# A change to a kernel

A Trainium2 kernel in raw Bass. Each change is traced through the code before it is run; then its result is given, and at the end why.

## The inputs

From the reference program:

~~~python
kernel_name = 'mk_xattn_ffn_d2_seqx_r8_c8d6c7'
~~~

The reference program's inputs, by name, type and shape:

~~~text
x: float32 [8, 256, 128]
ctx_1024: float32 [8, 64, 128]
mask_Bx1x1xS2_ik0: int32 [8, 1, 1, 64]
mask_1x1xSxS2_ik0: int32 [1, 1, 256, 64]
L0_xattn_Wq: float32 [128, 128]
L0_xattn_Wk: float32 [128, 128]
L0_xattn_Wv: float32 [128, 128]
L0_xattn_Wp: float32 [128, 128]
L0_xattn_bp: float32 [128]
L0_ffn_Wg: float32 [128, 16]
L0_ffn_bg: float32 [16]
L0_ffn_bias: float32 [16]
L0_ffn_W1: float32 [16, 128, 256]
L0_ffn_b1: float32 [16, 256]
L0_ffn_W2: float32 [16, 256, 128]
L0_ffn_b2: float32 [16, 128]
L1_xattn_Wq: float32 [128, 128]
L1_xattn_bq: float32 [128]
L1_xattn_Wk: float32 [128, 128]
L1_xattn_bk: float32 [128]
L1_xattn_Wv: float32 [128, 128]
L1_xattn_bv: float32 [128]
L1_ffn_Wg: float32 [128, 8]
L1_ffn_W1: float32 [8, 128, 512]
L1_ffn_b1: float32 [8, 512]
L1_ffn_W2: float32 [8, 512, 128]
L1_ffn_b2: float32 [8, 128]
~~~

## The kernel

This version passes the check below. Parts that the changes do not touch are left out, as marked.

~~~python
from contextlib import ExitStack
import concourse.bass as bass
from concourse import mybir
ALU = mybir.AluOpType
ACT = mybir.ActivationFunctionType
AX = mybir.AxisListType
F32 = mybir.dt.float32
BF16 = mybir.dt.bfloat16
I32 = mybir.dt.int32
U32 = mybir.dt.uint32
P = 128
B, S, D = 8, 256, 128
S2 = 64
H, DH = 16, 8
TOK = B * S
NT = TOK // P
QT = S // P
NC = H // 2
SCALE = DH ** -0.5
EPS = 1e-5
Q_PART = [0, 0, 0, 1, 1, 2]
K_PART = [0, 1, 2, 0, 1, 0]
NP = len(Q_PART)
KR = NP * 2 * DH
# ... lines 25 to 29 left out
U = 8
# ... lines 31 to 38 left out
def tensors(nc, ctx):
    m = Named()
    def sb(name, shape, dt=F32):
        return ctx.enter_context(nc.sbuf_tensor(name, shape, dt))
    m.ident = sb("ident", [P, P])
    m.identb = sb("identb", [P, P], BF16)
# ... lines 45 to 47 left out
    m.sel = sb("sel", [80, NC, P], BF16)
    m.hmask = sb("hmask", [KR, 2])
# ... lines 50 to 55 left out
    m.vb = [sb(f"vb{L}", [P, B, NC, 32]) for L in (0, 1)]
    m.kst = sb("kst", [KR, B, NC, 2, S2], BF16)
# ... lines 58 to 77 left out
    m.krep = sb("krep", [KR, NC, B, S2], BF16)
    m.mi = sb("mi", [P, 2, S2], I32)
    m.mf = sb("mf", [P, 2, S2])
    m.pi = sb("pi", [S2, B], I32)
    m.pf = sb("pf", [S2, B])
    m.subT = sb("subT", [S2, S])
    m.live = sb("live", [P, B, S], BF16)
    m.mb = sb("mb", [S2, B, S], BF16)
    m.st = sb("st", [P, 2, 2, QT, 6])
    m.mv = sb("mv", [P, 2, 2, QT, 2])
    m.ve = sb("ve", [P, 2, 2, QT])
    m.ln = sb("ln", [P, 2, 2, QT])
    m.g = sb("g", [P, 2, 2, QT])
    m.t = sb("t", [P, 2, 2, QT])
    m.u = sb("u", [P, 2, 2, QT])
    m.rs = sb("rs", [P, 2, 2, QT])
    m.xn = sb("xn", [P, 2, QT, D])
    m.xnT = sb("xnT", [P, 2, S])
    m.qf = sb("qf", [P, 2, S])
    m.qr = sb("qr", [P, 2, S])
# ... lines 98 to 104 stand in the diff
    m.oT = sb("oT", [P, 2, 2, S])
    m.rec = sb("rec", [P, 2, 2 * NC, 2])
    m.att = sb("att", [P, 2, 2 * NC, 2, DH])
    m.attT = sb("attT", [P, 2, S])
    m.xl = sb("xl", [P, 2, 2, QT, ROW])
    m.xlT = sb("xlT", [P, 2, S])
    m.lg = sb("lg", [P, NT, E0N])
    m.v8 = sb("v8", [P, NT, 8])
    m.i8 = sb("i8", [P, NT, 8], U32)
    m.oh = sb("oh", [P, 2, QT, 2, E0N], BF16)
    m.s1 = sb("s1", [P, 2, 2, E0N], BF16)
    m.s2 = sb("s2", [P, 3, 2, E0N], BF16)
    m.rt = sb("rt", [P, 2, QT, 2, E0N])
    m.rk = sb("rk", [P, 2, QT, 2])
    m.rb = sb("rb", [P, 2, QT, 2])
    m.ro = sb("ro", [P, 2, QT, 2])
    m.slf = sb("slf", [P, 2, QT, 2])
# ... lines 122 to 139 left out
    m.xbT = sb("xbT", [P, 2, S])
    m.hb = sb("hb", [P, 2, F0])
    m.hT = sb("hT", [P, 2, 4 * S])
# ... lines 143 to 145 left out
    m.ps = [ctx.enter_context(nc.psum_tensor(f"ps{i}", [P, 512], F32)) for i in range(8)]
# ... lines 147 to 159 left out
def mixture_kernel(nc, a, out):
    with ExitStack() as ctx:
# ... lines 162 to 165 left out
        PA, PT_, PO, PM, PJ, PG = m.ps[0:2], m.ps[2:4], m.ps[4], m.ps[5], m.ps[6], m.ps[7]
        sem = Named()
        sem.in_q = ctx.enter_context(nc.semaphore("in_q"))
        sem.in_l1 = ctx.enter_context(nc.semaphore("in_l1"))
        sem.in_small = ctx.enter_context(nc.semaphore("in_small"))
        sem.zero_ok = ctx.enter_context(nc.semaphore("zero_ok"))
        sem.vb_ok = ctx.enter_context(nc.semaphore("vb_ok"))
        sem.sub_ok = ctx.enter_context(nc.semaphore("sub_ok"))
        sem.xp_ok = ctx.enter_context(nc.semaphore("xp_ok"))
        sem.mb_ok = ctx.enter_context(nc.semaphore("mb_ok"))
        sem.v0_ok = ctx.enter_context(nc.semaphore("v0_ok"))
        sem.mb0_ok = ctx.enter_context(nc.semaphore("mb0_ok"))
        sem.in_const = ctx.enter_context(nc.semaphore("in_const"))
        sem.in_ctx = ctx.enter_context(nc.semaphore("in_ctx"))
        sem.in_mask = ctx.enter_context(nc.semaphore("in_mask"))
        sem.in_ffn = ctx.enter_context(nc.semaphore("in_ffn"))
        sem.in_w1 = ctx.enter_context(nc.semaphore("in_w1"))
        sem.filled = ctx.enter_context(nc.semaphore("filled"))
        sem.v_step = ctx.enter_context(nc.semaphore("v_step"))
        sem.a_step = ctx.enter_context(nc.semaphore("a_step"))
        sem.g_step = ctx.enter_context(nc.semaphore("g_step"))
        sem.ctx_ps = ctx.enter_context(nc.semaphore("ctx_ps"))
        sem.ctx_ok = ctx.enter_context(nc.semaphore("ctx_ok"))
        sem.k_ps = ctx.enter_context(nc.semaphore("k_ps"))
        sem.k_split = ctx.enter_context(nc.semaphore("k_split"))
        sem.krep_in = ctx.enter_context(nc.semaphore("krep_in"))
        sem.kst_ok = ctx.enter_context(nc.semaphore("kst_ok"))
        sem.v_ps = ctx.enter_context(nc.semaphore("v_ps"))
        sem.v_ok = ctx.enter_context(nc.semaphore("v_ok"))
        sem.sub_ps = ctx.enter_context(nc.semaphore("sub_ps"))
        sem.keep_ok = ctx.enter_context(nc.semaphore("keep_ok"))
        sem.live_ps = ctx.enter_context(nc.semaphore("live_ps"))
        sem.live_ok = ctx.enter_context(nc.semaphore("live_ok"))
        sem.var1 = ctx.enter_context(nc.semaphore("var1"))
        sem.guess1 = ctx.enter_context(nc.semaphore("guess1"))
        sem.xn_ok = ctx.enter_context(nc.semaphore("xn_ok"))
        sem.xn_ps = ctx.enter_context(nc.semaphore("xn_ps"))
        sem.xnT_ok = ctx.enter_context(nc.semaphore("xnT_ok"))
        sem.q_ps = ctx.enter_context(nc.semaphore("q_ps"))
        sem.qf_ok = ctx.enter_context(nc.semaphore("qf_ok"))
        sem.qh_ok = ctx.enter_context(nc.semaphore("qh_ok"))
        sem.qr_ok = ctx.enter_context(nc.semaphore("qr_ok"))
        sem.qm_ok = ctx.enter_context(nc.semaphore("qm_ok"))
        sem.ql_ok = ctx.enter_context(nc.semaphore("ql_ok"))
        sem.a_ps = ctx.enter_context(nc.semaphore("a_ps"))
        sem.mx_ok = ctx.enter_context(nc.semaphore("mx_ok"))
        sem.mx_ps = ctx.enter_context(nc.semaphore("mx_ps"))
        sem.rm_ok = ctx.enter_context(nc.semaphore("rm_ok"))
        sem.t_ps = ctx.enter_context(nc.semaphore("t_ps"))
        sem.pT_ok = ctx.enter_context(nc.semaphore("pT_ok"))
        sem.o_ps = ctx.enter_context(nc.semaphore("o_ps"))
        sem.oT_ok = ctx.enter_context(nc.semaphore("oT_ok"))
        sem.on_ps = ctx.enter_context(nc.semaphore("on_ps"))
        sem.att_ok = ctx.enter_context(nc.semaphore("att_ok"))
        sem.at_ps = ctx.enter_context(nc.semaphore("at_ps"))
        sem.attT_ok = ctx.enter_context(nc.semaphore("attT_ok"))
        sem.pj_ps = ctx.enter_context(nc.semaphore("pj_ps"))
        sem.x1_ok = ctx.enter_context(nc.semaphore("x1_ok"))
        sem.var2 = ctx.enter_context(nc.semaphore("var2"))
        sem.guess2 = ctx.enter_context(nc.semaphore("guess2"))
        sem.xl_ok = ctx.enter_context(nc.semaphore("xl_ok"))
        sem.xl2_ok = ctx.enter_context(nc.semaphore("xl2_ok"))
        sem.xl_ps = ctx.enter_context(nc.semaphore("xl_ps"))
        sem.xlT_ok = ctx.enter_context(nc.semaphore("xlT_ok"))
        sem.lg_ps = ctx.enter_context(nc.semaphore("lg_ps"))
        sem.lg_ok = ctx.enter_context(nc.semaphore("lg_ok"))
        sem.oh_ok = ctx.enter_context(nc.semaphore("oh_ok"))
        sem.rank_ps = ctx.enter_context(nc.semaphore("rank_ps"))
        sem.slot_ok = ctx.enter_context(nc.semaphore("slot_ok"))
        sem.cnt_ps = ctx.enter_context(nc.semaphore("cnt_ps"))
        sem.gate_d = ctx.enter_context(nc.semaphore("gate_d"))
        sem.gate_e = ctx.enter_context(nc.semaphore("gate_e"))
        sem.gate_ok = ctx.enter_context(nc.semaphore("gate_ok"))
        sem.table_ok = ctx.enter_context(nc.semaphore("table_ok"))
        sem.pad_ok = ctx.enter_context(nc.semaphore("pad_ok"))
        sem.padded = ctx.enter_context(nc.semaphore("padded"))
        sem.mbc_ok = ctx.enter_context(nc.semaphore("mbc_ok"))
        sem.bx_ps = ctx.enter_context(nc.semaphore("bx_ps"))
        sem.bxT_ok = ctx.enter_context(nc.semaphore("bxT_ok"))
        sem.place_ok = ctx.enter_context(nc.semaphore("place_ok"))
        sem.bh_ps = ctx.enter_context(nc.semaphore("bh_ps"))
        sem.bw_ok = ctx.enter_context(nc.semaphore("bw_ok"))
        sem.bh_ok = ctx.enter_context(nc.semaphore("bh_ok"))
        sem.by_ps = ctx.enter_context(nc.semaphore("by_ps"))
        sem.by_ok = ctx.enter_context(nc.semaphore("by_ok"))
        sem.ex_ps = ctx.enter_context(nc.semaphore("ex_ps"))
        sem.exT_ok = ctx.enter_context(nc.semaphore("exT_ok"))
        sem.eh_ps = ctx.enter_context(nc.semaphore("eh_ps"))
        sem.ehT_ok = ctx.enter_context(nc.semaphore("ehT_ok"))
        sem.ey_ps = ctx.enter_context(nc.semaphore("ey_ps"))
        sem.ey_ok = ctx.enter_context(nc.semaphore("ey_ok"))
        sem.eb_in = ctx.enter_context(nc.semaphore("eb_in"))
        sem.xo_ok = ctx.enter_context(nc.semaphore("xo_ok"))
        sem.stored = ctx.enter_context(nc.semaphore("stored"))
# ... lines 260 to 266 stand in the diff
        EN = [E0N, E1N]
        block = ctx.enter_context(nc.Block())
        def wait(eng, which, value):
            if not isinstance(value, int) or value > 0:
                eng.wait_ge(which, value)
        def eight(engine, table, j, top):
# ... lines 273 to 279 stand in the diff
                        stage(L, i + lead, *more)
        def store(sp, b):
            sp.wait_ge(sem.xo_ok, b + 1)
            sp.dma_start(out.rearrange("b s d -> (b s) d")[b * S:(b + 1) * S, :].rearrange("(t p) d -> p t d", p=P),
                         m.x[:, 2 * b:2 * b + 2, :]).then_inc(sem.stored, 16)
        @block.sync
        def _(sp):
            for dst, src in ((m.ident[:], a["c_ident"]),
                             (m.ctxr[:], a["ctx_1024"].rearrange("b k d -> (b k) d").rearrange("(t p) d -> p t d", p=P)),
                             (wk[0][:], a["L0_xattn_Wk"]), (wv[0][:], a["L0_xattn_Wv"])):
                sp.dma_start(dst, src).then_inc(sem.in_ctx, 16)
            def load_x(g):
                sp.dma_start(m.x[:, 4 * g:4 * g + 4, :], a["x"].rearrange("b s d -> (b s) d")[2 * g * S:2 * (g + 1) * S, :]
                             .rearrange("(t p) d -> p t d", p=P)).then_inc(in_x[g], 16)
            load_x(0)
            sp.dma_start(wq[0][:], a["L0_xattn_Wq"]).then_inc(sem.in_q, 16)
            def ffn_weights(L, b):
                E, EE = slice(2 * b, 2 * b + 2), 2 * b
                for dst, src in ((m.w1_0[:, EE * F0:(EE + 2) * F0].rearrange("p (e f) -> p e f", e=2), a["L0_ffn_W1"][E].rearrange("e d f -> d e f")),
                                 (m.w2_0[:, 0, EE * D:(EE + 2) * D].rearrange("p (e d) -> p e d", e=2), a["L0_ffn_W2"][E, 0:P, :].rearrange("e f d -> f e d")),
                                 (m.w2_0[:, 1, EE * D:(EE + 2) * D].rearrange("p (e d) -> p e d", e=2), a["L0_ffn_W2"][E, P:2 * P, :].rearrange("e f d -> f e d")),
                                 (m.b2_0[:, EE * D:(EE + 2) * D], a["L0_ffn_b2"][E].rearrange("e d -> (e d)").partition_broadcast(P))):
                    sp.dma_start(dst, src).then_inc(sem.in_ffn, 16)
            def fill(L, b):
                if b == 0:
                    sp.wait_ge(sem.in_const, 16 * 8)
                    sp.wait_ge(sem.zero_ok, 1)
                    sp.dma_start(xs0[PAD0:PAD0 + P, :], m.padrow[:, 0:ROW]).then_inc(sem.filled, 16)
                sp.dma_start(xs1[b * REG1 + CAP:b * REG1 + 2 * CAP, :].rearrange("(p r) d -> p (r d)", r=2),
                             m.padrow[:]).then_inc(sem.filled, 16)
                if b % 2:
                    i = b // 2
                    sp.dma_start(ys[1][i * 1024:(i + 1) * 1024, :].rearrange("(p r) d -> p (r d)", r=8),
                                 m.zero).then_inc(sem.filled, 16)
            def k_rows(L):
                for i, part in enumerate(K_PART):
                    sp.wait_ge(sem.k_split, 3 * L + part + 1)
                    if i == 0 and L == 1:
                        sp.wait_ge(sem.kst_ok, 1)
                    sp.dma_start(m.krep[16 * i:16 * i + 16, :, :, :].rearrange("r c b k -> r c (b k)"),
                                 [m.kh, m.km, m.kl][part][:, :]).then_inc(sem.krep_in, 16)
            k_rows(0)
            load_x(1)
# ... lines 323 to 333 stand in the diff
                    for done in back[L]:
                        sp.wait_ge(done, 16 * (NB0 if L == 0 else 2 * E1N) // len(back[L]))
                if n >= 2:
                    sp.wait_ge(sem.mbc_ok, n - 1)
                for k in range(2):
# ... lines 339 to 351 stand in the diff
                sp.dma_start(xs0[bass.ds(r, P), :], m.padrow[:, 0:ROW]).then_inc(sem.padded, 16)
            sp.wait_ge(sem.table_ok, 1)
            for done in sent[0]:
                sp.wait_ge(done, 16 * NT)
            sp.wait_ge(sem.padded, 16 * E0N)
            sp.wait_ge(sem.filled, 16 * (1 + E1N + 4))
            def load_block(j, u, wait):
                if u == 0:
                    row[:] = eight(mybir.EngineType.SP, m.blk_r, j, PAD0)
                r = row[u]
                if wait is not None:
                    sp.wait_ge(sem.place_ok, wait)
                sp.dma_start(m.xb[:, u, :], xs0[bass.ds(r, P), :]).then_inc(xb_in[u], 16)
            row = []
# ... lines 366 to 383 stand in the diff
            for e in range(E1N):
                if e >= 4:
                    sp.wait_ge(back[1][e % 4], 32 * (e // 4))
                r = sp.value_load(m.blk_r[0:1, e:e + 1], min_val=0, max_val=E1N * REG1 - CAP)
                for h in range(2):
                    sp.dma_start(m.xb[:, 2 * (e % 4) + h, :], xs1[bass.ds(r + h * P, P), :]).then_inc(xb_in[e % 4], 16)
            for b in range(B):
                back_rows(1, b)
                if b >= 1:
                    store(sp, b - 1)
            store(sp, B - 1)
            sp.wait_ge(sem.stored, 16 * B)
        @block.tensor
        def _(pe):
            mm = pe.matmul
            pe.wait_ge(sem.in_ctx, 16 * 4)
            for t in range(4):
# ... lines 401 to 403 left out
            mm(PA[1][:, :], wk[0][:], m.ctxT[:]).then_inc(sem.k_ps, 1)
            for L in (0, 1):
                if L == 1:
                    pe.wait_ge(sem.in_l1, 16 * 6)
                for g in range(2):
                    if L == 1:
                        pe.wait_ge(sem.v_ok, g + 1)
                    for b in range(4):
                        i = mm(PT_[g][:, b * P:(b + 1) * P], m.ctxD[:, 4 * g + b, :], wv[L][:])
                    i.then_inc(sem.v_ps, 1)
            pe.wait_ge(sem.keep_ok, 1)
            for t in range(2):
                i = pe.transpose(PG[0:S2, t * P:(t + 1) * P], m.mf[:, t, :], m.ident[:])
            i.then_inc(sem.sub_ps, 1)
            def masks_and_keys():
                pe.wait_ge(sem.k_split, 1)
                pe.wait_ge(sem.keep_ok, 2)
                pe.wait_ge(sem.qr_ok, 1)
                for g in range(4):
                    mm([PA[0], PA[1], PO, PJ][g][:], m.onesb[0:S2, :], m.keep[:, 2 * g:2 * g + 2, :]).then_inc(sem.live_ps, 1)
                pe.wait_ge(sem.v_ok, 4)
# ... lines 425 to 439 stand in the diff
            def q_product(L, b):
                n = B * L + b
# ... lines 442 to 457 stand in the diff
                if L == 1:
# ... lines 459 to 474 stand in the diff
                if u == 0:
                    pe.wait_ge(sem.rm_ok, n + 1)
                if 4 * n + u >= 2:
                    pe.wait_ge(sem.pT_ok, 4 * n + u - 1)
# ... lines 479 to 485 stand in the diff
                n = B * L + b
                if n == 0 or n == B:
                    pe.wait_ge(sem.v_ok, 2 * L + 2)
                pe.wait_ge(sem.pT_ok, 4 * n + 4)
                if n >= 1:
                    pe.wait_ge(sem.att_ok, n)
                for c in range(NC):
                    r = 32 * (c % 4)
                    i = mm(PO[r:r + 32, (c // 4) * S:(c // 4 + 1) * S], vb[L][:, b, c, :], m.pT[:, c, :])
                i.then_inc(sem.o_ps, 1)
            def o_transpose(L, b):
                n = B * L + b
                pe.wait_ge(sem.oT_ok, n + 1)
                for t in range(QT):
                    for g in range(2):
                        i = pe.transpose(PO[:, (2 * t + g) * P:(2 * t + g + 1) * P], m.oT[:, n % 2, g, t * P:(t + 1) * P], m.ident[:])
# ... lines 502 to 533 stand in the diff
                i.then_inc(sem.lg_ps, 1)
# ... lines 535 to 540 stand in the diff
                mm(o[0], m.onesb[:], m.s2[:, (b + 2) % 3, :, 0:EN[L]], start=False, stop=True, skip_group_check=True)
                mm(o[1], m.upper[:], oh[1], start=False, stop=False, skip_group_check=True)
                mm(o[1], m.onesb[:], m.s1[:, n % 2, :, 0:EN[L]], start=False, stop=True, skip_group_check=True).then_inc(sem.rank_ps, 1)
            def counts(L):
# ... lines 545 to 563 stand in the diff
                    wait(pe, sem.bxT_ok, s - 1)
                    pe.wait_ge(xb_in[u], (s - u) * (16 // U) + 16)
                    pe.transpose(m.ps[u % 2][:, 0:P], m.xb[:, u, 0:D], m.ident[:]).then_inc(sem.bx_ps, 1)
                if first <= 1 <= last:
                    pe.wait_ge(sem.bxT_ok, s)
                    pe.wait_ge(sem.bw_ok, s)
                    wait(pe, sem.bh_ok, s - 2)
                    for g in range(2):
                        i = pe.matmul(m.ps[2 + (u - 1) % 2][:, g * P:(g + 1) * P], m.w1b[:, (u - 1) % 2, g * P:(g + 1) * P],
                                      m.xbT[:, (u - 1) % 2, 0:P])
                    i.then_inc(sem.bh_ps, 1)
                if first <= 2 <= last:
                    if (s - 2) % 8 == 0:
                        expert.extend(eight(mybir.EngineType.PE, m.blk_e, s - 2, E0N - 1))
                    e = expert[s - 2]
                    pe.wait_ge(sem.bh_ok, s - 1)
                    wait(pe, sem.by_ok, s - 3)
# ... lines 581 to 587 left out
            for s in range(NB0 + 2):
                block_step(s, s % U, first=max(0, s - NB0 + 1), last=s)
            pe.wait_ge(sem.by_ok, NB0)
            steps(1, order(1))
            counts(1)
            def expert_x(e):
                pe.wait_ge(xb_in[e % 4], 16 * (NB0 // U) + 32 * (e // 4 + 1))
                if e >= 1:
                    pe.wait_ge(sem.exT_ok, e)
                for t in range(2):
                    i = pe.transpose(PM[:, t * P:(t + 1) * P], m.xb[:, 2 * (e % 4) + t, 0:D], m.ident[:])
                i.then_inc(sem.ex_ps, 1)
            def expert_h(e):
                pe.wait_ge(sem.exT_ok, e + 1)
                for g in range(4):
                    if 4 * e + g >= 4:
                        pe.wait_ge(sem.ehT_ok, 4 * e + g - 3)
                    mm(m.ps[g][:, 0:S], m.w1_1[:, e, g * P:(g + 1) * P], m.xbT[:, e % 2, :]).then_inc(sem.eh_ps, 1)
            def expert_y(e):
                if e >= 2:
                    pe.wait_ge(sem.ey_ok, e - 1)
                o = [PJ, PG][e % 2]
                pe.wait_ge(sem.ehT_ok, 4 * e + 4)
                for t in range(2):
                    for g in range(4):
                        i = mm(o[:, t * P:(t + 1) * P], m.hT[:, e % 2, g * S + t * P:g * S + (t + 1) * P], m.w2_1[:, e, g, :],
# ... lines 614 to 626 left out
        def _(dve):
# ... lines 628 to 632 left out
            tt, ts, stt, copy = dve.tensor_tensor, dve.tensor_scalar, dve.scalar_tensor_tensor, dve.tensor_copy
            dve.memset(m.onesb[:], 1.0)
            dve.memset(m.rm[:], 0.0)
            dve.memset(m.s2[:], 0.0)
            dve.wait_ge(sem.ctx_ps, 1)
            copy(m.ctxT[:], PA[0][:])
            for h in range(2):
                i = copy(m.ctxD.rearrange("p b (h k) -> p b h k", h=2)[:, :, h, :], PA[0][:].rearrange("p (b k) -> p b k", b=B))
            i.then_inc(sem.ctx_ok, 1)
            def keys(L):
                dve.wait_ge(sem.krep_in, 16 * NP * (L + 1))
                if L == 1:
                    dve.wait_ge(sem.t_ps, 4 * B)
                for h in range(2):
                    i = ts(m.kst[:, :, :, h, :], m.krep[:].rearrange("r c b k -> r b c k"), m.hmask[:, h:h + 1], None, ALU.mult)
                i.then_inc(sem.kst_ok, 1)
            def split_keys(L):
                if L == 1:
                    dve.wait_ge(sem.in_l1, 16 * 6)
                    dve.wait_ge(sem.krep_in, 16 * NP)
                dve.wait_ge(sem.k_ps, L + 1)
                then(ts(m.kf[:], [PA[1], PT_[0]][L][:], m.bk[:, 0:1] if L else 0.0, None, ALU.add))
                copy(m.kh[:], m.kf[:]).then_inc(sem.k_split, 1)
                dve.wait_ge(sem.k_split, 3 * L + 1)
                then(tt(m.kr[:], m.kf[:], m.kh[:], ALU.subtract))
                copy(m.km[:], m.kr[:]).then_inc(sem.k_split, 1)
                dve.wait_ge(sem.k_split, 3 * L + 2)
                tt(m.kl[:], m.kr[:], m.km[:], ALU.subtract).then_inc(sem.k_split, 1)
            def split_values(L):
                if L == 1:
                    dve.wait_ge(sem.in_l1, 16 * 6)
                for g in range(2):
                    dve.wait_ge(sem.v_ps, 2 * L + g + 1)
                    for h in range(2):
                        rows = slice(64 * h, 64 * h + 64)
                        src = PT_[g][rows, :].rearrange("p (b c h d) -> p b c h d", b=4, c=NC, h=2)[:, :, :, h, :]
                        dst = vb[L][rows, 4 * g:4 * g + 4, :, 8 * h:8 * h + 8]
                        if L == 0:
                            i = copy(dst, src)
                        else:
                            bv = m.bv[rows, :].rearrange("p (c h d) -> p c h d", c=NC, h=2)[:, :, h, :]
                            i = tt(dst, src, bv.unsqueeze(1).broadcast_to([64, 4, NC, DH]), ALU.add)
                    i.then_inc(sem.v_ok, 1)
            def constants_and_live():
                dve.wait_ge(sem.in_const, 16 * 8)
                copy(m.identb[:], m.ident[:])
                copy(m.upper[:], m.upperf[:])
                for g in range(4):
                    dve.wait_ge(sem.live_ps, g + 1)
                    ts(m.live[:, 2 * g:2 * g + 2, :], [PA[0], PA[1], PO, PJ][g][:].rearrange("p (b q) -> p b q", b=2), 1.0, None,
# ... lines 683 to 690 left out
            copy(m.sel[:].rearrange("p c k -> p (c k)"), m.self32[:])
# ... lines 692 to 708 left out
            def combine(L, b):
                n = B * L + b
                dve.wait_ge(yl_in[n % 2], 32 * (n // 2 + 1))
# ... lines 712 to 719 left out
            def statistics1(L, b):
# ... lines 721 to 727 left out
            def normal1(L, b):
                n = B * L + b
                root(0, n, sem.guess1)
                wait(dve, sem.xn_ps, n - 1)
                for t in range(QT):
                    i = ts(m.xn[:, n % 2, t, :], m.x[:, 2 * b + t, :], m.mv[:, 0, n % 2, t, 0:1], m.rs[:, 0, n % 2, t:t + 1],
                           ALU.subtract, ALU.mult)
                i.then_inc(sem.xn_ok, 1)
            def q_biased(L, b):
                n = B * L + b
                dve.wait_ge(sem.q_ps, n + 1)
                stt(m.qf[:, n % 2, :], PJ[:, 0:S], m.bq[:, 0:1], m.live[:, b, :], ALU.add, ALU.mult).then_inc(sem.qf_ok, 1)
            def q_rest(L, b):
                n = B * L + b
                dve.wait_ge(sem.qh_ok, n + 1)
                src = m.qf[:, n % 2, :] if L else PJ[:, 0:S]
                tt(m.qr[:, n % 2, :], src, m.qh[:, n % 2, :], ALU.subtract).then_inc(sem.qr_ok, 1)
            def q_low(L, b):
                n = B * L + b
                dve.wait_ge(sem.qm_ok, n + 1)
                if n >= 2:
                    dve.wait_ge(qst_in[n % 2], 16 * NP * (n // 2))
                tt(m.ql[:, n % 2, :], m.qr[:, n % 2, :], m.qm[:, n % 2, :], ALU.subtract).then_inc(sem.ql_ok, 1)
            def maximum(L, b, u):
                n = B * L + b
                dve.wait_ge(sem.a_ps, 4 * n + u + 1)
                if u == 0:
                    wait(dve, sem.mx_ps, n - 1)
                dve.tensor_reduce(m.mx[:, n % 2, u // 2, 8 * (u % 2):8 * (u % 2) + 8],
                                  PA[u % 2][:].rearrange("p (h k) -> p h k", h=8), AX.X, ALU.max).then_inc(sem.mx_ok, 1)
            def normalise(L, b):
                n = B * L + b
                dve.wait_ge(sem.on_ps, n + 1)
                o = PO[:].rearrange("p (g j) -> p g j", j=32)
                then(dve.reciprocal(m.rec[:, n % 2, :, :], o[:, :, 16:18]))
                if L == 0:
                    wait(dve, sem.at_ps, n - 1)
                tt(m.att[:, n % 2, :, :, :], o[:, :, 0:16].rearrange("p g (h d) -> p g h d", h=2),
                   m.rec[:, n % 2, :, :].unsqueeze(3).broadcast_to([P, 16, 2, DH]), ALU.mult).then_inc(sem.att_ok, 1)
            def residual(L, b):
                n = B * L + b
                x = m.x[:, 2 * b:2 * b + 2, :]
                if L == 0:
                    dve.wait_ge(sem.pj_ps, b + 1)
                    dve.wait_ge(sem.xp_ok, b + 1)
                    add = PJ[:, 0:S].rearrange("p (t d) -> p t d", t=QT)
# ... lines 774 to 776 left out
                tt(x, x, add, ALU.add).then_inc(sem.x1_ok, 1)
                dve.wait_ge(sem.x1_ok, n + 1)
                statistics(1, n, b, sem.var2)
            def normal2(L, b):
                n = B * L + b
                root(1, n, sem.guess2)
# ... lines 783 to 792 left out
            def choose(L, b):
                n, E = B * L + b, EN[L]
                dve.wait_ge(sem.lg_ps, n + 1)
                lg, src = m.lg[:, 2 * b:2 * b + 2, 0:E], PG[:, 0:2 * E].rearrange("p (t e) -> p t e", t=QT)
                then(copy(lg, src) if L else tt(lg, src, m.bgs[:].unsqueeze(1).broadcast_to([P, QT, E]), ALU.add))
# ... lines 798 to 807 left out
                tt(m.s2[:, b % 3, :, 0:E], m.s1[:, n % 2, :, 0:E], m.oh[:, n % 2, 1, :, 0:E], ALU.add).then_inc(sem.oh_ok, 1)
            def places(L, b):
                n, E = B * L + b, EN[L]
                dve.wait_ge(sem.rank_ps, n + 1)
                rank = PG[:, 64:64 + 4 * E].rearrange("p (t k e) -> p t k e", t=QT, k=2)
# ... lines 813 to 821 left out
                if L == 0:
                    stt(dst, idx, float(REG0), rb, ALU.mult, ALU.add).then_inc(sem.slot_ok, 1)
                else:
                    then(stt(slf, idx, float(REG1), rb, ALU.mult, ALU.add))
                    tt(dst, slf, ro, ALU.add).then_inc(sem.slot_ok, 1)
# ... lines 827 to 845 left out
            def table(L):
                dve.wait_ge(sem.cnt_ps, L + 1)
                E = EN[L]
                then(copy(m.cnt[0:1, :, 0:E], PG[0:1, 0:2 * E].rearrange("p (k e) -> p k e", k=2)))
# ... lines 850 to 857 left out
                then(stt(m.toi[:], c0, float(P - 1), c1, ALU.add, ALU.add))
                then(ts(m.tot[:], m.toi[:], 7, None, ALU.logical_shift_right))
                then(copy(r[1], m.tot[:]))
                then(dve.memset(r[2], 1.0))
                then(dve.tensor_tensor_scan(r[3], r[2], r[1], 0.0, ALU.mult, ALU.add))
                then(tt(r[4], r[3], r[1], ALU.subtract))
                then(stt(r[5], ie, float(REG0), c1, ALU.mult, ALU.subtract))
                then(stt(r[6], r[4], float(-P), r[5], ALU.mult, ALU.add))
                over = [1, NB0, E0N]
                then(tt(m.tc[:], r[3].unsqueeze(1).broadcast_to(over), m.grid[:], ALU.is_le))
                then(dve.tensor_reduce(m.be[:], m.tc[:], AX.X, ALU.add))
                then(tt(m.tc[:], m.be[:].unsqueeze(2).broadcast_to(over), ie.unsqueeze(1).broadcast_to(over), ALU.is_equal))
                then(tt(m.td[:], m.tc[:], r[6].unsqueeze(1).broadcast_to(over), ALU.mult))
                then(dve.tensor_reduce(m.br[:], m.td[:], AX.X, ALU.add))
                then(stt(m.bs[:], m.grid[:, :, 0], float(P), m.br[:], ALU.mult, ALU.add))
                then(ts(m.br[:], m.be[:], float(E0N), 1e8, ALU.is_ge, ALU.mult))
                then(stt(m.bs[:], m.bs[:], float(UP0), m.br[:], ALU.add, ALU.add))
# ... lines 875 to 891 stand in the diff
            keys(1)
            def block_step(s, u, first=0, last=2):
                if first <= 0:
                    if s % 8 == 0:
                        expert.extend(eight(mybir.EngineType.DVE, m.blk_e, s, E0N - 1))
                    wait(dve, sem.bh_ps, s - 1)
                    copy(m.w1b[:, u % 2, :], m.w1_0[:, bass.ds(expert[s] * F0, F0)]).then_inc(sem.bw_ok, 1)
                    dve.wait_ge(sem.bx_ps, s + 1)
                    copy(m.place[:, s:s + 1], m.xb[:, u, D:ROW].bitcast(I32)).then_inc(sem.place_ok, 1)
                if first <= 2 <= last:
                    e = expert[s - 2]
                    v = (u - 2) % U
                    dve.wait_ge(sem.by_ps, s - 1)
                    wait(dve, back[0][v], (s - 2 - v) * (16 // U))
                    dve.tensor_tensor(m.yb[:, v, :], m.ps[6 + (u - 2) % 2][:, 0:D],
                                      m.b2_0[:, bass.ds(e * D, D)], ALU.add).then_inc(sem.by_ok, 1)
            dve.wait_ge(sem.in_ffn, 16 * 4 * B)
            dve.wait_ge(sem.table_ok, 1)
            expert = []
            for s in range(NB0 + 2):
                block_step(s, s % U, first=max(0, s - NB0 + 1), last=s)
            steps(1, order(1))
# ... lines 914 to 916 left out
            for e in range(E1N):
# ... lines 918 to 920 left out
                for t in range(2):
                    i = tt(m.yb[:, 2 * (e % 4) + t, :], [PJ, PG][e % 2][:, t * P:(t + 1) * P], m.b2_1[:, e * D:(e + 1) * D], ALU.add)
# ... lines 923 to 927 left out
        def _(act):
            fn = act.activation
            def copy(o, i):
                return fn(o, i, ACT.Copy)
            def guess(v, n, ready, var):
                ve, ln, g = (x[:, v, n % 2, :] for x in (m.ve, m.ln, m.g))
                act.wait_ge(var, n + 1)
                steps_done[0] += 1
                fn(ln, ve, ACT.Ln).then_inc(sem.a_step, 1)
                act.wait_ge(sem.a_step, steps_done[0])
                fn(g, ln, ACT.Exp, scale=-0.5).then_inc(ready, 1)
            steps_done = [0]
            def guess1(L, b):
                guess(0, B * L + b, sem.guess1, sem.var1)
            def guess2(L, b):
                guess(1, B * L + b, sem.guess2, sem.var2)
            def xnT(L, b):
                n = B * L + b
                act.wait_ge(sem.xn_ps, n + 1)
                wait(act, sem.q_ps, n - 1)
                copy(m.xnT[:, n % 2, :], PM[:, 0:S]).then_inc(sem.xnT_ok, 1)
            def q_high(L, b):
                n = B * L + b
                act.wait_ge(sem.qf_ok if L else sem.q_ps, b + 1 if L else n + 1)
                if n >= 2:
                    act.wait_ge(qst_in[n % 2], 16 * NP * (n // 2))
                copy(m.qh[:, n % 2, :], m.qf[:, n % 2, :] if L else PJ[:, 0:S]).then_inc(sem.qh_ok, 1)
            def q_middle(L, b):
                n = B * L + b
                act.wait_ge(sem.qr_ok, n + 1)
                copy(m.qm[:, n % 2, :], m.qr[:, n % 2, :]).then_inc(sem.qm_ok, 1)
            def maxima(L, b):
                n = B * L + b
                act.wait_ge(sem.mx_ps, n + 1)
# ... lines 962 to 968 stand in the diff
                if u == 0:
                    wait(act, sem.o_ps, n)
                fn(m.pT[:, 2 * u:2 * u + 2, :].rearrange("p c q -> p (c q)"), PT_[u % 2][:], ACT.Exp, scale=SCALE).then_inc(sem.pT_ok, 1)
            def sums(L, b):
                n = B * L + b
                act.wait_ge(sem.o_ps, n + 1)
                wait(act, sem.on_ps, n - 1)
                copy(m.oT[:, n % 2, :, :].rearrange("p g q -> p (g q)"), PO[:]).then_inc(sem.oT_ok, 1)
            def attT(L, b):
                act.wait_ge(sem.at_ps, b + 1)
                wait(act, sem.pj_ps, b - 1)
                copy(m.attT[:, b % 2, :], PM[:, 0:S]).then_inc(sem.attT_ok, 1)
            def xlT(L, b):
                n = B * L + b
                act.wait_ge(sem.xl_ps, n + 1)
# ... lines 984 to 992 stand in the diff
                    fn(m.wa[:], m.wa[:], ACT.Exp)
                fn(m.wc[:], m.wd[:], ACT.Exp).then_inc(sem.gate_e, 1)
            act.preload_act_table_set("natural_log_exp_and_others")
            for dst, src in ((m.upperf[:], a["c_upper"]), (m.self32[:], a["c_sel"]), (m.hmask[:], a["c_hmask"]),
                             (m.iota_e[:], a["c_iota"]), (m.ids[:], a["c_ids"]), (m.side[:], a["c_side"]),
                             (m.padrow[:], a["c_pad"]), (m.grid[:], a["c_grid"])):
                act.dma_start(dst, src).then_inc(sem.in_const, 16)
            act.dma_start(m.mi[:], a["mask_1x1xSxS2_ik0"].rearrange("a b q k -> (a b q) k").rearrange("(t p) k -> p t k", p=P)).then_inc(sem.in_mask, 16)
            act.dma_start(m.pi[:], a["mask_Bx1x1xS2_ik0"]).then_inc(sem.in_mask, 16)
            for dst, src in ((wv[1][:], a["L1_xattn_Wv"]), (wk[1][:], a["L1_xattn_Wk"]), (wq[1][:], a["L1_xattn_Wq"]),
                             (m.bk[:], a["L1_xattn_bk"]), (m.bq[:], a["L1_xattn_bq"]),
                             (m.bv[:], a["L1_xattn_bv"].partition_broadcast(P))):
                act.dma_start(dst, src).then_inc(sem.in_l1, 16)
            for dst, src in ((m.wp[:], a["L0_xattn_Wp"]), (m.bp[:], a["L0_xattn_bp"].partition_broadcast(P)),
                             (m.wg0[:], a["L0_ffn_Wg"]), (m.bg0[:, 0, :], a["L0_ffn_bg"].partition_broadcast(P)),
                             (m.bg0[:, 1, :], a["L0_ffn_bias"].partition_broadcast(P)), (m.wg1[:], a["L1_ffn_Wg"]),
                             (m.b1_1[:], a["c_b1T"]), (m.b1_0[:], a["c_b1T0"])):
                act.dma_start(dst, src).then_inc(sem.in_small, 16)
            act.wait_ge(sem.sub_ps, 1)
            copy(m.subT[:], PG[0:S2, 0:S]).then_inc(sem.sub_ok, 1)
            steps(0, order(0))
            gates(0)
            def block_step(s, u, first=0, last=1):
                if first <= 0:
                    act.wait_ge(sem.bx_ps, s + 1)
                    wait(act, sem.bh_ps, s - 1)
                    copy(m.xbT[:, u % 2, 0:P], m.ps[u % 2][:, 0:P]).then_inc(sem.bxT_ok, 1)
                if first <= 1 <= last:
# ... lines 1021 to 1031 left out
            for s in range(NB0 + 1):
                block_step(s, s % U, first=max(0, s - NB0 + 1), last=s)
            steps(1, order(1))
            gates(1)
            def expert_x(e):
                act.wait_ge(sem.ex_ps, e + 1)
                wait(act, sem.eh_ps, 4 * (e - 1))
                copy(m.xbT[:, e % 2, :], PM[:, 0:S]).then_inc(sem.exT_ok, 1)
            expert_x(0)
            for e in range(E1N):
                for g in range(4):
# ... lines 1043 to 1045 left out
                    fn(m.hT[:, e % 2, g * S:(g + 1) * S], m.ps[g][:, 0:S], ACT.Gelu_apprx_tanh,
# ... lines 1047 to 1050 left out
        def _(pool):
            def send(L):
                for b in range(B):
# ... lines 1054 to 1062 left out
                    pool.wait_ge(sem.slot_ok, n + 1)
# ... lines 1064 to 1069 left out
            def return_rows(L, rows, places, done):
                pool.indirect_dma_start(ys[L], bass.IndirectOffsetOnAxis(ap=places.bitcast(U32), axis=0), rows, None,
# ... lines 1072 to 1082 left out
            pool.wait_ge(sem.sub_ok, 1)
# ... lines 1084 to 1100 left out
            for j in range(NB0):
                u = j % U
# ... lines 1103 to 1114 left out
def constants():
    import numpy as np
    sel = np.zeros((80, NC, 2, S2), np.float32)
    for k in range(S2):
        sel[k, :, :, k] = MASK
    for h in range(H):
        sel[64 + h, h // 2, h % 2, :] = -1.0
    p = np.arange(P)
    hmask = np.zeros((KR, 2), np.float32)
    for r in range(KR):
# ... lines 1125 to 1132 left out
    return {"c_ident": np.eye(P, dtype=np.float32), "c_upper": np.triu(np.ones((P, P), np.float32), 1),
            "c_sel": sel.reshape(80, NC * P), "c_hmask": hmask,
# ... lines 1135 to 1137 left out
def kernel(**inputs):
# ... lines 1139 to 1145 left out
    for L in (0, 1):
        for w in ("Wq", "Wk"):
            data[f"L{L}_xattn_{w}"] = data[f"L{L}_xattn_{w}"].reshape(D, NC, 2 * DH).transpose(0, 2, 1).reshape(D, D)
    data["c_b1T0"] = data.pop("L0_ffn_b1").reshape(E0N, 2, P).transpose(2, 0, 1)
    data["c_b1T"] = data.pop("L1_ffn_b1").reshape(E1N, 4, P).transpose(2, 0, 1)
    for w in ("bq", "bk"):
        data[f"L1_xattn_{w}"] = data[f"L1_xattn_{w}"].reshape(NC, 2 * DH).T.reshape(P, 1)
# ... lines 1153 to 1157 left out
    out = nc.dram_tensor("out_0", (B, S, D), F32, kind="ExternalOutput").ap()
# ... lines 1159 to 1161 left out
~~~

## The check

Each version is built for the chip and then run in the instruction-level simulator with its race detector on. The run must end, and the outputs must be finite and agree with the reference within bounds. A version can fail by a data race, a semaphore race, a deadlock, NaN or inf, wrong values, a read of memory that it has not written, or a refusal by the build. The simulator fills memory that was never written with NaN and refuses most reads of bytes that still belong to an earlier tile. The race detector takes semaphore waits and drains, with what follows from them, as order. Queue order serves between TensorE's matmuls and transposes, except in the row-tile case below; on another engine it does not order a compute instruction's write after an earlier compute instruction's read, whatever the distance. It also counts as data races, when nothing orders them, two engines on one PSUM bank and 32-partition quadrant, reads included; two matmuls from different row tiles of one tiling mode into one bank and quadrant; and two Pool instructions in which different Q7 cores both read or both write the same 16 partitions, the cores being counted from each operand's start partition. A wait on an engine's compute instruction covers its earlier compute instructions. Most reads of SBUF or PSUM bytes last written under another tensor's name are refused, padding included.

## Change 1, to the kernel above

~~~diff
--- before.py
+++ after.py
@@ -98,7 +98,7 @@
     m.qh = sb("qh", [P, 2, S], BF16)
     m.qm = sb("qm", [P, 2, S], BF16)
     m.ql = sb("ql", [P, 2, S], BF16)
-    m.qst = sb("qst", [KR, 2, NC, S], BF16)
+    m.qst = sb("qst", [KR, 3, NC, S], BF16)
     m.mx = sb("mx", [P, 2, QT, H], BF16)
     m.rm = sb("rm", [80, 2, S], BF16)
     m.pT = sb("pT", [P, NC, S])
@@ -260,7 +260,7 @@
         def sems(name, n):
             return [ctx.enter_context(nc.semaphore(f"{name}{i}")) for i in range(n)]
         in_x = sems("in_x", 4)
-        qst_in, yl_in, xb_in = sems("qst_in", 2), sems("yl_in", 2), sems("xb_in", U)
+        qst_in, yl_in, xb_in = sems("qst_in", 3), sems("yl_in", 2), sems("xb_in", U)
         sent = [sems("sent_a", 2), sems("sent_b", 2)]
         back = [sems("back_a", U), sems("back_b", 4)]
         wq, wk, wv, vb = m.wq, m.wk, m.wv, m.vb
@@ -273,7 +273,7 @@
             return nc.values_load_multi_w_load_instructions(
                 table[0:1, j:j + 8], engines=[engine], min_val=0, max_val=top,
                 skip_runtime_bounds_check_because="table() bounds them")[1]
-        def steps(L, order, first=-2, end=B + 1):
+        def steps(L, order, first=-3, end=B + 2):
             for i in range(first, end):
                 for stage, lead, *more in order:
                     if 0 <= i + lead < B:
@@ -323,11 +323,11 @@
             def q_rows(L, b):
                 n = B * L + b
                 src, ready = [m.qh, m.qm, m.ql], [sem.qh_ok, sem.qm_ok, sem.ql_ok]
-                if n >= 2:
-                    sp.wait_ge(sem.t_ps, 4 * (n - 1))
+                if n >= 3:
+                    sp.wait_ge(sem.t_ps, 4 * (n - 2))
                 for i, part in enumerate(Q_PART):
                     sp.wait_ge(ready[part], n + 1)
-                    sp.dma_start(m.qst[16 * i:16 * i + 16, n % 2, :, :], src[part][:, n % 2, :]).then_inc(qst_in[n % 2], 16)
+                    sp.dma_start(m.qst[16 * i:16 * i + 16, n % 3, :, :], src[part][:, n % 2, :]).then_inc(qst_in[n % 3], 16)
             def back_rows(L, b):
                 n = B * L + b
                 if b == 0:
@@ -339,13 +339,11 @@
                     sp.dma_start(m.yl[:, n % 2, k, :, :],
                                  ys[L][k * TOK + b * S:k * TOK + (b + 1) * S, :].rearrange("(t p) d -> p t d", p=P)
                                  ).then_inc(yl_in[n % 2], 16)
-            steps(0, [(q_rows, 1)], end=1)
+            steps(0, [(q_rows, 2)], end=-1)
             k_rows(1)
             load_x(2)
             load_x(3)
-            ffn_weights(0, 0)
-            steps(0, [(q_rows, 1), (ffn_weights, 0), (fill, 0)], first=1)
-            fill(0, 0)
+            steps(0, [(q_rows, 2), (ffn_weights, 0), (fill, 0)], first=-1)
             sp.wait_ge(sem.pad_ok, 1)
             for e in range(E0N):
                 r = sp.value_load(m.pad_r[0:1, e:e + 1], min_val=0, max_val=PAD0)
@@ -366,18 +364,14 @@
             for j in range(NB0):
                 load_block(j, j % U, j - U + 1 if j >= U else None)
             sp.wait_ge(sem.by_ok, NB0)
+            def first_results(L, b):
+                back_rows(0, b)
             def expert_weights(L, e):
                 sp.dma_start(m.w1_1[:, e, :], a["L1_ffn_W1"][e]).then_inc(sem.in_w1, 16)
                 sp.dma_start(m.w2_1[:, e, :, :], a["L1_ffn_W2"][e].rearrange("(c p) d -> p c d", p=P)).then_inc(sem.in_w1, 16)
                 if e == 0:
                     sp.dma_start(m.b2_1, a["L1_ffn_b2"].rearrange("e d -> (e d)").partition_broadcast(P)).then_inc(sem.in_w1, 16)
-            for i in range(-2, B + 1):
-                if 0 <= i + 2 < B:
-                    back_rows(0, i + 2)
-                if 0 <= i + 1 < B:
-                    q_rows(1, i + 1)
-                if 0 <= i < B:
-                    expert_weights(1, i)
+            steps(1, [(first_results, 3), (q_rows, 2), (expert_weights, 0)])
             sp.wait_ge(sem.table_ok, 2)
             for done in sent[1]:
                 sp.wait_ge(done, 16 * NT)
@@ -425,15 +419,15 @@
                 mm(PT_[0][:, :], wk[1][:], m.ctxT[:]).then_inc(sem.k_ps, 1)
                 pe.wait_ge(sem.live_ok, 4)
                 pe.wait_ge(sem.k_split, 4)
+            read = {"PM": None, "PJ": None, "PG": (sem.sub_ok, 1)}
+            def after_read(bank):
+                if read[bank]:
+                    pe.wait_ge(read[bank][0], read[bank][1])
             def xn_transpose(L, b):
                 n = B * L + b
                 pe.wait_ge(sem.xn_ok, n + 1)
-                if L == 0 and b >= 2:
-                    pe.wait_ge(sem.attT_ok, b - 1)
-                if n >= 2:
-                    pe.wait_ge(sem.xlT_ok, n - 2)
-                if n >= 1:
-                    pe.wait_ge(sem.xnT_ok, n)
+                after_read("PM")
+                read["PM"] = (sem.xnT_ok, n + 1)
                 for t in range(QT):
                     i = pe.transpose(PM[:, t * P:(t + 1) * P], m.xn[:, n % 2, t, :], m.ident[:])
                 i.then_inc(sem.xn_ps, 1)
@@ -442,16 +436,14 @@
                 if n == 0:
                     pe.wait_ge(sem.in_q, 16)
                 pe.wait_ge(sem.xnT_ok, n + 1)
-                if n >= 1:
-                    pe.wait_ge(sem.qr_ok, n)
-                if L == 0 and b >= 2:
-                    pe.wait_ge(sem.x1_ok, b - 1)
+                after_read("PJ")
+                read["PJ"] = (sem.qr_ok, n + 1)
                 mm(PJ[:, 0:S], wq[L][:], m.xnT[:, n % 2, :]).then_inc(sem.q_ps, 1)
             def scores(L, b, u):
                 n, t, g = B * L + b, u // 2, u % 2
                 if u == 0:
                     pe.wait_ge(sem.kst_ok, L + 1)
-                    pe.wait_ge(qst_in[n % 2], 16 * NP * (n // 2 + 1))
+                    pe.wait_ge(qst_in[n % 3], 16 * NP * (n // 3 + 1))
                 if 4 * n + u >= 2:
                     pe.wait_ge(sem.mx_ok, 4 * n + u - 1)
                 o = PA[u % 2]
@@ -459,16 +451,16 @@
                     mm(o[:, :], m.mb[:, b, t * P:(t + 1) * P], m.sel[0:S2, 0:4, :], start=True, stop=False,
                        skip_group_check=True)
                 for c in range(4):
-                    i = mm(o[:, c * P:(c + 1) * P], m.qst[:, n % 2, 4 * g + c, t * P:(t + 1) * P],
+                    i = mm(o[:, c * P:(c + 1) * P], m.qst[:, n % 3, 4 * g + c, t * P:(t + 1) * P],
                            m.kst[:, b, 4 * g + c, :, :], start=(L == 0), stop=True, skip_group_check=True)
                 i.then_inc(sem.a_ps, 1)
             def max_transpose(L, b):
                 n = B * L + b
                 pe.wait_ge(sem.mx_ok, 4 * n + 4)
-                if n >= 2:
-                    pe.wait_ge(sem.slot_ok, n - 1)
+                after_read("PG")
+                read["PG"] = (sem.rm_ok, n + 1)
                 for t in range(QT):
-                    i = pe.transpose(PG[:, :].bitcast(BF16)[64:64 + H, t * P:(t + 1) * P], m.mx[:, n % 2, t, :], m.identb[:])
+                    i = pe.transpose(PG[:, :].bitcast(BF16)[64:64 + H, S + t * P:S + (t + 1) * P], m.mx[:, n % 2, t, :], m.identb[:])
                 i.then_inc(sem.mx_ps, 1)
             def scores_T(L, b, u):
                 n = B * L + b
@@ -479,7 +471,7 @@
                 for c in range(2):
                     o = PT_[u % 2][:, c * S:(c + 1) * S]
                     mm(o, m.sel[:, 2 * u + c, :], m.rm[:, n % 2, :], start=(c == 0), stop=False, skip_group_check=True)
-                    i = mm(o, m.kst[:, b, 2 * u + c, :, :], m.qst[:, n % 2, 2 * u + c, :], start=False, stop=True,
+                    i = mm(o, m.kst[:, b, 2 * u + c, :, :], m.qst[:, n % 3, 2 * u + c, :], start=False, stop=True,
                            skip_group_check=True)
                 i.then_inc(sem.t_ps, 1)
             def values(L, b):
@@ -502,32 +494,32 @@
                 i.then_inc(sem.on_ps, 1)
             def att_transpose(L, b):
                 pe.wait_ge(sem.att_ok, b + 1)
-                pe.wait_ge(sem.xnT_ok, b + 1 if b == B - 1 else b + 2)
-                if b >= 1:
-                    pe.wait_ge(sem.xlT_ok, b)
+                after_read("PM")
+                read["PM"] = (sem.attT_ok, b + 1)
                 for t in range(QT):
                     i = pe.transpose(PM[:, t * P:(t + 1) * P], m.att[:, b % 2, 8 * t:8 * t + 8, :, :], m.ident[:])
                 i.then_inc(sem.at_ps, 1)
             def project(L, b):
                 pe.wait_ge(sem.in_small, 16 * 8)
                 pe.wait_ge(sem.attT_ok, b + 1)
-                pe.wait_ge(sem.qr_ok, b + 1 if b == B - 1 else b + 2)
+                after_read("PJ")
+                read["PJ"] = (sem.x1_ok, b + 1)
                 for t in range(QT):
                     i = mm(PJ[:, t * P:(t + 1) * P], m.attT[:, b % 2, t * P:(t + 1) * P], m.wp[:])
                 i.then_inc(sem.pj_ps, 1)
             def xl_transpose(L, b):
                 n = B * L + b
                 pe.wait_ge(sem.xl_ok, n + 1)
-                pe.wait_ge(sem.xnT_ok, B * L + min(b + 2, B - 1) + 1)
-                if L == 0:
-                    pe.wait_ge(sem.attT_ok, b + 1)
+                after_read("PM")
+                read["PM"] = (sem.xlT_ok, n + 1)
                 for t in range(QT):
                     i = pe.transpose(PM[:, t * P:(t + 1) * P], m.xl[:, n % 2, 0, t, 0:D], m.ident[:])
                 i.then_inc(sem.xl_ps, 1)
             def router(L, b):
                 n = B * L + b
                 pe.wait_ge(sem.xlT_ok, n + 1)
-                pe.wait_ge(sem.rm_ok, B * L + min(b + 1, B - 1) + 1)
+                after_read("PG")
+                read["PG"] = (sem.oh_ok, n + 1)
                 for t in range(QT):
                     o = PG[:, t * EN[L]:(t + 1) * EN[L]]
                     i = mm(o, m.xlT[:, n % 2, t * P:(t + 1) * P], [m.wg0, m.wg1][L][:])
@@ -535,6 +527,8 @@
             def ranks(L, b):
                 n, w = B * L + b, 2 * EN[L]
                 pe.wait_ge(sem.oh_ok, n + 1)
+                after_read("PG")
+                read["PG"] = (sem.slot_ok, n + 1)
                 o = [PG[:, 64 + t * w:64 + (t + 1) * w] for t in range(QT)]
                 oh = [m.oh[:, n % 2, t, :, 0:EN[L]] for t in range(QT)]
                 mm(o[0], m.upper[:], oh[0], start=True, stop=False, skip_group_check=True)
@@ -545,19 +539,16 @@
                 pe.wait_ge(sem.slot_ok, B * (L + 1))
                 mm(PG[:, 0:2 * EN[L]], m.onesb[:], m.s2[:, (B - 1) % 3, :, 0:EN[L]]).then_inc(sem.cnt_ps, 1)
             def order(L):
-                o = [(scores, 0, 0), (scores, 0, 1)]
+                o = [(xn_transpose, 2), (scores_T, 0, 0), (scores_T, 0, 1), (q_product, 2), (scores, 1, 0), (ranks, -2),
+                     (scores_T, 0, 2), (scores, 1, 1), (scores_T, 0, 3)]
                 if L == 0:
-                    o += [(att_transpose, -1)]
-                o += [(scores, 0, 2)]
-                if L == 0:
-                    o += [(project, -1)]
-                o += [(scores, 0, 3), (xn_transpose, 1), (q_product, 1), (max_transpose, 0), (scores_T, 0, 0),
-                      (scores_T, 0, 1), (xl_transpose, -1), (scores_T, 0, 2), (scores_T, 0, 3), (router, -1),
-                      (values, 0), (o_transpose, 0), (ranks, -1)]
-                return o
-            steps(0, order(0), end=0)
+                    o += [(att_transpose, -1), (scores, 1, 2), (project, -1), (scores, 1, 3), (values, 0)]
+                else:
+                    o += [(scores, 1, 2), (scores, 1, 3), (values, 0)]
+                return o + [(max_transpose, 1), (xl_transpose, -1), (o_transpose, 0), (router, -1)]
+            steps(0, order(0), end=-1)
             masks_and_keys()
-            steps(0, order(0), first=0)
+            steps(0, order(0), first=-1)
             counts(0)
             def block_step(s, u, first=0, last=2):
                 if first <= 0:
@@ -875,17 +866,16 @@
                 then(ts(m.blk_r[:, 0:NB0], m.bs[:], float(PAD0), None, ALU.min))
                 ts(m.blk_e[:, 0:NB0], m.be[:], float(E0N - 1), None, ALU.min).then_inc(sem.table_ok, 1)
             def order(L):
-                o = [(maximum, 0, 0), (maximum, 0, 1), (normal1, 1), (maximum, 0, 2), (residual, -1), (maximum, 0, 3)]
-                if L == 1:
-                    o += [(q_biased, 1)]
-                return o + [(q_rest, 1), (normal2, -1), (q_low, 1), (statistics1, 2), (choose, -1), (normalise, 0), (places, -1)]
-            steps(0, order(0), end=0)
+                o = [(normalise, -1)] + ([(q_biased, 2)] if L == 1 else []) + [(q_rest, 2), (choose, -2), (q_low, 2)]
+                return o + [(maximum, 1, 0), (maximum, 1, 1), (places, -2), (residual, -1), (maximum, 1, 2), (normal2, -1),
+                            (maximum, 1, 3), (statistics1, 3), (normal1, 3)]
+            steps(0, order(0), end=-1)
             constants_and_live()
             keys(0)
             split_keys(1)
             dve.wait_ge(sem.in_small, 16 * 8)
             tt(m.bgs[:], m.bg0[:, 0, :], m.bg0[:, 1, :], ALU.add)
-            steps(0, order(0), first=0)
+            steps(0, order(0), first=-1)
             gates(0)
             table(0)
             dve.memset(m.s2[:, 2, :, :], 0.0)
@@ -962,7 +952,7 @@
                 wait(act, sem.t_ps, 4 * (n - 1))
                 if L == 1:
                     copy(m.rm[0:S2, n % 2, :], m.mb[:, b, :])
-                copy(m.rm[64:64 + H, n % 2, :], PG[:].bitcast(BF16)[64:64 + H, 0:S]).then_inc(sem.rm_ok, 1)
+                copy(m.rm[64:64 + H, n % 2, :], PG[:].bitcast(BF16)[64:64 + H, S:2 * S]).then_inc(sem.rm_ok, 1)
             def weights(L, b, u):
                 n = B * L + b
                 act.wait_ge(sem.t_ps, 4 * n + u + 1)
@@ -984,9 +974,8 @@
                 wait(act, sem.lg_ps, n - 1)
                 copy(m.xlT[:, n % 2, :], PM[:, 0:S]).then_inc(sem.xlT_ok, 1)
             def order(L):
-                o = [(attT, -1)] if L == 0 else []
-                return o + [(xnT, 1), (guess2, -1), (q_high, 1), (maxima, 0), (q_middle, 1), (weights, 0, 0), (weights, 0, 1),
-                            (xlT, -1), (weights, 0, 2), (weights, 0, 3), (guess1, 2), (sums, 0)]
+                return [(xnT, 2), (weights, 0, 0), (weights, 0, 1), (q_high, 2), (q_middle, 2), (weights, 0, 2), (weights, 0, 3)] + (
+                    [(attT, -1)] if L == 0 else []) + [(guess2, -1), (sums, 0), (maxima, 1), (xlT, -1), (guess1, 3)]
             def gates(L):
                 act.wait_ge(sem.gate_d, L + 1)
                 if L == 1:
~~~

### Trace

**Step 1. Hunks in order.**
- `m.qst`: the ring goes from 2 to 3 slots, `[KR, 3, NC, S]` BF16.
- `qst_in` becomes three semaphores.
- `steps` defaults become first=-3, end=B+2.
- `q_rows`: waits `t_ps` at 4(n-2) from n=3, writes slot n%3 and increments `qst_in[n % 3]`. Its source is still n%2.
- SP prologue: q_rows at lead 2, `ffn_weights`/`fill` in one steps call, and layer 1 through `first_results`.
- PE: a `read` tracker for PM, PJ and PG replaces the literal waits. `scores` and `scores_T` read slot n%3.
- `max_transpose` output and the ACT read of it move to bf16 columns S..2S.
- PE, DVE and ACT: new orders, with prologue splits at -1.
- `sems("qst_in", 3)` is used by name in `q_low` and `q_high`, which no hunk touches.

**Step 2. Size of the ring.** One slot is NC*S*2 = 8*256*2 = 4096 bytes per partition, so growth is 4 KiB. Declarations are left out, so the total cannot be formed. Nothing printed shows an overflow.

**Step 3. Prologue.** Does PE start with its inputs available?
- At i=-3, DVE runs `statistics1(0)` and `normal1(0)`, and ACT runs `guess1(0)`.
- At i=-2, PE runs `xn_transpose(0)` and `q_product(0)`. ACT runs `xnT(0)`, `q_high(0)`, `q_middle(0)`. DVE runs `q_rest(0)`, `q_low(0)`, then statistics and normal for 1. SP runs `q_rows(0)`.
- `masks_and_keys` then waits `qr_ok` 1, which has been produced, and writes PJ. PE next waits `live_ok` 4, so `q_product(1)` overwrites PJ only after DVE has read it.
- At i=-1, `scores(0, u)` waits `qst_in[0] >= 96` and `kst_ok` 1. `k_rows(1)` on SP needs `k_split` 4..6 from `split_keys(1)`, which DVE runs before its i=-1 tick.

No cycle appears here.

**Step 4. PSUM banks.** Does the tracker keep the last reader?
- PM at tick 1: `xn_transpose(3)` sets `xnT_ok` 4, `att_transpose(0)` waits it and sets `attT_ok` 1, and `xl_transpose(0)` waits that and sets `xlT_ok` 1. `xn_transpose(4)` waits that one.
- PJ: `q_product(3)` sets `qr_ok` 4, `project(0)` waits it and sets `x1_ok` 1, and `q_product(4)` waits that.
- PG: `max_transpose(2)` sets `rm_ok` 3, `router(0)` sets `oh_ok` 1, `ranks(0)` sets `slot_ok` 1, and `max_transpose(3)` waits that.

Each write follows the preceding read. Both sides of the moved columns match: the PE writes `S + t * P` and ACT reads `S:2 * S`, on partitions 64..79.

**Step 5. A middle tick across engines.** At i=1, DVE runs `maximum(2,0)`, `maximum(2,1)`, then `residual(0)`, which waits `pj_ps` 1.
- PE has issued `scores(2,0)` and `scores(2,1)`, then `att_transpose(0)`, `scores(2,2)` (needs `mx_ok` 9, given by `maximum(2,0)`) and `project(0)`.
- ACT reaches `attT(0)` after `weights(1,3)`.
- `guess2(0)` follows `residual(0)`, so `normal2(0)` and `xl_transpose(0)` are served.
- At i=2, `choose(0)` precedes `maximum(3,0)`. PE's `ranks(0)` stands after `scores(3,0)`, and `places(0)` after `maximum(3,1)`. PE reaches `scores(3,1)` without needing `places`.

This order advances.

**Step 6. The ring on the SP side.** `q_rows(3)` overwrites slot 0, last read by `scores_T(0, 3)`. It waits `t_ps >= 4*(3-2) = 4`, so that read is over. `q_rows(4)` waits 8. Consumers of n wait `16 * NP * (n // 3 + 1)` on `qst_in[n % 3]`: 96 for n=0..2, 192 for n=3..5, 288 for n=6..8. These agree with 96 increments per n.

**Step 7. The source buffers qh, qm and ql.** They keep two slots, and their reuse is guarded by lines that no hunk alters. In `q_high`: `if n >= 2: act.wait_ge(qst_in[n % 2], 16 * NP * (n // 2))`. `q_low` has the same wait on DVE. Increments now go to `qst_in[n % 3]`: semaphore 0 gets n=0,3,6,..., semaphore 1 gets n=1,4,7,..., semaphore 2 gets n=2,5,... Do the old values remain reachable?
- n=2: `qst_in[0] >= 96`, given by n=0.
- n=3: `qst_in[1] >= 96`, given by n=1.
- n=4: `qst_in[0] >= 192`, given by n=0 and n=3. `q_rows(3)` needs only `t_ps` 4 and the outputs of n=3, so it completes.
- n=5: `qst_in[1] >= 192`, given by n=1 and n=4. `q_rows(4)` needs `t_ps` 8, from tick 1.
- n=6: `qst_in[0] >= 288`. Earlier contributions are n=0 and n=3 only, 192 in all. The third 96 belongs to n=6 itself.

`q_rows(6)` starts with part 0 and waits `sem.qh_ok, n + 1`, that is 7. The seventh `qh_ok` comes from the copy in `q_high(6)`, which stands behind the wait for 288. SP waits for ACT and ACT for SP. No other printed line increments `qst_in`.

**Step 8. Does a race come before that?** The wait at n=4 names n=3's transfers, while qh slot 0 was last read by n=2's, on `qst_in[2]`. `q_high(4)` waits `q_ps` 5. `q_product(4)` is in PE tick 2, after `scores(2, 0)` in tick 1, which waited `qst_in[2] >= 96`, so n=2's reads are covered. `q_low(4)` waits `qm_ok` 5, which follows the same chain. For n=5, `scores(3, 0)` in tick 2 waited `qst_in[0] >= 192` before `q_product(5)` in tick 3. Both are ordered.

Could a foreign increment meet a wait for 96 or 192 early? `q_rows(3)` follows `q_rows(2)` on SP, which waited `ql_ok` 3, after `q_low(2)`'s own wait. It also waits `t_ps` 4, after `scores(0)`'s wait. No semaphore race is seen before the stop.

**Step 9. The halt.** At tick i=4, layer 0, ACT stops at `q_high(6)`. DVE stops at `q_rest(6)` on `qh_ok` 7, SP at `q_rows(6)`, and PE soon after, on `mx_ok` or on weights that ACT never produces. The skill page on hangs lists an unsatisfiable set of semaphore waits first among causes.

**Step 10. Weighing.** Bank tracking, the ring's consumers and the new prologue hold in the printed lines. The stale n%2 waits in `q_high` and `q_low` demand 288 at n=6 from a semaphore that can hold only 192 by then. That is certain on every schedule, with no earlier race found. The forecast is a deadlock in layer 0 at batch 6.

Verdict before the run: it deadlocks (chance of passing: 2 in 100).

### Result

The version deadlocked.

~~~text
DeadlockException: Deadlock detected!
simulate(): machine quiescent with 15 timeline(s) still parked — deadlock:
  Core 0: ACT waits for SP, SP waits for ACT.
  Core 0: ACT is stuck at I-6961 (Activation, kernel.py:921): qst_in0 (Sem196) is 192 and must be >= 288. SP I-188 (DMACopy, kernel.py:330) would add 16, but SP is stuck at it; 23 more instructions would add to it.
  Core 0: SP is stuck at I-188 (DMACo
~~~

## Trying a fix

Step 7 found this fault: `qst_in0` at 192 needing 288 is ACT's `q_high(6)` wait, and SP's DMACopy is `q_rows(6)`, parked for `qh_ok` 7. The message is cut at SP. `q_low` repeats the stale index. Both waits must name batch n-2's transfers: semaphore `(n - 2) % 3`, use `(n - 2) // 3 + 1`.

~~~diff
--- before.py
+++ after.py
@@ -738,5 +738,5 @@
                 dve.wait_ge(sem.qm_ok, n + 1)
                 if n >= 2:
-                    dve.wait_ge(qst_in[n % 2], 16 * NP * (n // 2))
+                    dve.wait_ge(qst_in[(n - 2) % 3], 16 * NP * ((n - 2) // 3 + 1))
                 tt(m.ql[:, n % 2, :], m.qr[:, n % 2, :], m.qm[:, n % 2, :], ALU.subtract).then_inc(sem.ql_ok, 1)
             def maximum(L, b, u):
@@ -941,5 +941,5 @@
                 act.wait_ge(sem.qf_ok if L else sem.q_ps, b + 1 if L else n + 1)
                 if n >= 2:
-                    act.wait_ge(qst_in[n % 2], 16 * NP * (n // 2))
+                    act.wait_ge(qst_in[(n - 2) % 3], 16 * NP * ((n - 2) // 3 + 1))
                 copy(m.qh[:, n % 2, :], m.qf[:, n % 2, :] if L else PJ[:, 0:S]).then_inc(sem.qh_ok, 1)
             def q_middle(L, b):
~~~

At n=6 the waits become `qst_in[1] >= 192`, supplied by batches 1 and 4. Every later count likewise rests on batch n-2. The next increments of that semaphore come from `q_rows(n + 1)`, behind `qh_ok` n+2 and `ql_ok` n+1, hence after both waits. The patch takes no space. The remaining risk is an ordering fault in layer 1 or in left-out lines, which the run never reached; a pass is likely. Chance of passing: 85 in 100.

The patched version passed the check.

The run confirms that the two waits closed the stop at batch 6 and that no other check fires; it was not run on a chip. The patch cures the fault: each wait now names batch n-2's copies, and the three-slot ring and the new orders stay whole, with nothing given up. The two hunks ran together, so neither is proven alone, though the old `q_low` wait would still lack batch 6's last copy, which needs `ql_ok` 7. The "must" of the try is too strict: in the new PE order `scores(n - 2, 0)`, which waits for batch n-2's copies, stands before `q_product(n)`, so the chain of step 8 also orders the reuse. Dropping the two waits was not run.

## Why change 1 failed

The reuse of a buffer has to be ordered after the transfers that last read it, and the count of a wait has to be reachable from increments that do not stand behind that wait. The change broke the second rule. The two-slot sources are freed by batch n-2. In the passing kernel two semaphores matched two slots, so n=0, 2 and 4 had given the same wait its full count by n=6. The cycle does not depend on the simulator, so a chip would hang too (not run).

The trace in hindsight. Step 7 decided it: it found the waits that no hunk touches and counted what they could receive by n=6.

Step 9 is false where it says PE stops "on `mx_ok` or on weights that ACT never produces". In tick 4 `scores(5, 0)` needs `mx_ok` 19 and has 20. PE then reaches `ranks(2)`, which needs `oh_ok` 3. `choose(2)` would lead to it, but stands behind `q_rest(6)` on DVE. So PE stops at `ranks(2)`. Step 1 is false where it gives ACT a prologue split at -1: the split stands on PE, DVE and SP, while ACT keeps one `steps(0, order(0))`.

The first result settles the stop at n=6 and that no check fired earlier. The patched version's pass covers, for the simulator, the bank tracking of step 4, including the left-out lines that were not judged.

To carry over. When the number of slots in a ring of buffers and of its semaphores changes, recount every wait on those semaphores, including those that guard a different buffer still two slots deep. Index such a wait by the transfer it really waits for, here n-2.
